# A change to a kernel

A Trainium2 kernel in raw Bass. Each change is traced through the code before it is run; then its result is given, and at the end why.

## The inputs

From the reference program:

~~~python
kernel_name = 'mk_hybrid_d1_jaxref_r4_891d67'
~~~

The reference program's inputs, by name, type and shape:

~~~text
L0_attn_a_x: float32 [8, 512, 256]
L0_attn_a_w_qkv: float32 [256, 3072]
L0_attn_a_w_out: float32 [1024, 256]
L0_attn_a_b_out: float32 [256]
L0_attn_b_w_aq: float32 [256, 8, 128]
L0_attn_b_w_ak: float32 [256, 8, 128]
L0_attn_b_w_av: float32 [256, 8, 128]
L0_attn_b_w_ao: float32 [8, 128, 256]
L0_ffn_norm_w: float32 [256]
L0_ffn_gate_w: float32 [8, 256]
L0_ffn_gate_b: float32 [8]
L0_ffn_mlp1_w: float32 [8, 512, 256]
L0_ffn_mlp1_b: float32 [8, 512]
L0_ffn_mlp2_w: float32 [8, 256, 256]
L0_ffn_mlp2_b: float32 [8, 256]
~~~

## The kernel

This version passes the check below. Parts that the changes do not touch are left out, as marked.

~~~python
from contextlib import ExitStack
import numpy as np
import concourse.bass as bass
from concourse import mybir
F32 = mybir.dt.float32
F32R = mybir.dt.float32r
I32 = mybir.dt.int32
U32 = mybir.dt.uint32
ALU = mybir.AluOpType
ACT = mybir.ActivationFunctionType
AX = mybir.AxisListType.X
NB, N, D = 8, 512, 256
TT = N // 128
NT = NB * TT
NU = NB * 8
E, HID = 8, 256
# ... lines 17 to 23 left out
EPS = float(np.finfo(np.float32).eps)
# ... lines 25 to 36 left out
def program(nc, T):
    ctx = ExitStack()
    def sem(name):
        return ctx.enter_context(nc.semaphore(name))
    def dram(name, shape):
        return nc.dram_tensor(name, shape, F32).ap()
    with ctx:
        def sb(name, shape, dt=F32, c=ctx):
            return c.enter_context(nc.sbuf_tensor(name, shape, dt))
# ... lines 46 to 56 left out
            return rows.rearrange("(p t) d -> p t d", p=128)
# ... lines 58 to 64 stand in the diff
        stage = sb("stage", [128, 2, 512])
        WO = sb("WO", [128, 8, D])
        bh = sb("bh", [128, 48], F32R)
        bl = sb("bl", [128, 48], F32R)
        w1 = sb("w1", [128, NT])
        w2 = sb("w2", [128, NT])
# ... lines 71 to 104 left out
        d_cst, v_mh, d_gw = sem("d_cst"), sem("v_mh"), sem("d_gw")
        d_wo = sem("d_wo")
        d_w1s, p_w1, d_w1o, d_w, d_w2 = (sem(n) for n in ("d_w1s", "p_w1", "d_w1o", "d_w", "d_w2"))
        r_ms, r_rk, r_op, r_sl, r_c = (sem(n) for n in ("r_ms", "r_rk", "r_op", "r_sl", "r_c"))
        d_sc, d_z, r_cn, r_tab, r_et, r_sel = (sem(n) for n in ("d_sc", "d_z", "r_cn", "r_tab", "r_et", "r_sel"))
        d_id, r_val, r_st, r_ls = (sem(n) for n in ("d_id", "r_val", "r_st", "r_ls"))
        d_g, f_x = [sem(f"d_g{i}") for i in range(4)], sem("f_x")
        a_whi, v_wlo = sem("a_whi"), sem("v_wlo")
        d_st = [sem(f"d_st{i}") for i in range(8)]
        d_b0, a_bh, v_bl, d_b1 = sem("d_b0"), sem("a_bh"), sem("v_bl"), sem("d_b1")
        class Phase:
            def __init__(self, s, nx):
                self.m_x, self.m_qk, self.m_v, self.m_s = (sem(n + s) for n in ("m_x", "m_qk", "m_v", "m_s"))
                self.m_t, self.m_o, self.m_y = (sem(n + s) for n in ("m_t", "m_o", "m_y"))
                self.m_h, self.m_lg = sem("m_h" + s), sem("m_lg" + s)
# ... lines 120 to 130 stand in the diff
                self.d_x = [sem(f"d_x{i}{s}") for i in range(nx)]
                self.d_h, self.d_r = sem("d_h" + s), sem("d_r" + s)
# ... lines 133 to 319 left out
        def places(e, ph, k, piece):
# ... lines 321 to 328 left out
            elif piece == 2:
                e.scalar_tensor_tensor(pl[:, 1, 0:n], v, 0.0, cst[:, C_PAD + off:C_PAD + off + n], ALU.is_equal,
                                       ALU.mult).then_inc(r_st, 1)
            elif piece == 3:
                e.tensor_scalar(w, v, -1.0, 0.0, ALU.add, ALU.max).then_inc(r_st, 1)
# ... lines 334 to 336 left out
            else:
                e.scalar_tensor_tensor(place[:, off:off + n], v, -1.0, pl[:, 1, 0:n], ALU.add, ALU.add).then_inc(r_ls, 1)
        def attention_a():
            c = ExitStack()
            def b(name, shape, dt=F32):
# ... lines 342 to 348 stand in the diff
                Wl = b("Wl", [128, 2, 3072], F32R)
# ... lines 350 to 361 left out
                X = b("X", [128, 3, TT, D])
                xn = b("xn", [128, TT, D])
                mn, rs, rc = (b(n, [128, 3, 4]) for n in ("mn", "rs", "rc"))
                sts, mvs, ves, rstds, hh, ss, r2, lg, v8, i8, if8, dv = gate_buffers(b)
# ... lines 366 to 379 left out
                def tensor(e):
# ... lines 381 to 494 left out
                    def outproj(bt, half):
# ... lines 496 to 509 left out
                        for t2 in range(2):
                            t = half * 2 + t2
                            for ch in range(8):
                                i = e.matmul(bank[7][:, t2 * 256:t2 * 256 + 256], OT[:, ch, t * 128:(t + 1) * 128],
# ... lines 514 to 520 stand in the diff
                            if bt < NB - 1:
                                e.wait_ge(v_v, 8 * bt + 15)
                        else:
                            e.wait_ge(q.a_hT, 2 * bt + 1)
                        turn4(hh, kc, q.m_h)
# ... lines 526 to 532 stand in the diff
                                             gw[:, kc], start=kc == 0, stop=kc == 1)
# ... lines 534 to 592 left out
                def scalar(e):
# ... lines 594 to 616 left out
                    def exps(h):
# ... lines 618 to 621 left out
                        for t in range(TT):
                            ps = P[:, pb, OFF[t]:OFF[t] + (t + 1) * 128]
                            i = e.activation(ps, ps, ACT.Exp, bias=mn[:, pb, t:t + 1], scale=-1.0,
                                             accum_out=rs[:, pb, t:t + 1])
# ... lines 626 to 634 left out
                    def heads(u):
                        e.wait_ge(q.m_o, u + 1)
                        if u == 0:
                            e.wait_ge(v_wlo, 12)
# ... lines 639 to 652 stand in the diff
                            e.wait_ge(q.m_lg, bt)
                        if kc == 0 and bt == 0:
                            e.wait_ge(d_w1o, 32 * E)
                        e.copy(hT[:, kc], bank[7][:]).then_inc(q.a_hT, 1)
                    def ratio(bt):
                        e.wait_ge(q.v_top, 11 * bt + 10)
                        e.activation(dv[:], dv[:], ACT.Exp).then_inc(q.a_ev, 1)
# ... lines 660 to 673 left out
                    e.copy(bh[:], stage[:, 0, 0:48]).then_inc(a_bh, 1)
                    high(2, 0)
                    for u in range(NU):
                        bt, p = divmod(u, 8)
                        nx = bt + 1 < NB
                        for hl in range(2):
                            h = 2 * u + hl
                            copy_p(h, 0)
                            copy_p(h, 1)
# ... lines 683 to 690 stand in the diff
                                high(u + 2 + hl, 1 - hl)
                            if p == 1 and nx:
                                x_high(bt + 1, hl)
                            if p == 3 and bt and hl:
                                gate_high(bt - 1, 0)
# ... lines 696 to 702 stand in the diff
                        cs = slice(cn * 512, (cn + 1) * 512)
# ... lines 704 to 706 left out
                    def stats(w, bt, t):
                        if t == 0 and w == 0:
                            e.wait_ge(q.d_x[bt % 3], 16 * (bt // 3) + 16)
                        elif t == 0:
                            e.wait_ge(q.v_x1, 2 * bt + 2)
                        e.bn_stats(sts[:, w, t], X[:, bt % 3, t]).then_inc(q.v_st[w], 1)
                    def gather_stats(w, bt):
# ... lines 714 to 717 left out
                    def normal(w, bt, t):
                        if t == 0:
                            e.wait_ge(q.p_rs[w], 2 * bt + 2)
                            if w == 0 and bt > 2:
                                e.wait_ge(q.d_r, 16 * bt - 32)
                            elif w:
                                e.wait_ge(q.m_x, turned(min(bt + 1, NB - 1), 1))
                                if bt > NB - 3:
# ... lines 726 to 742 stand in the diff
                                        ALU.subtract).then_inc(q.v_xT, 1)
# ... lines 744 to 756 left out
                    def maxima(h, t):
# ... lines 758 to 763 left out
                        e.tensor_tensor_reduce(out=P[:, pb, OFF[t]:OFF[t] + w], in0=score(h, t),
                                               in1=tab[:, 512 - w:512], scale=-SLOPES[h % 16], scalar=3e38, op0=ALU.add,
                                               op1=ALU.min, accum_out=mn[:, pb, t:t + 1]).then_inc(q.v_mx, 1)
# ... lines 767 to 771 left out
                    def residual(bt, half):
                        k = bt % 3
                        e.wait_ge(q.m_y, 2 * bt + half + 1)
                        e.wait_ge(p_xb, 4 * bt + 4)
                        xh = X[:, k, 2 * half:2 * half + 2]
# ... lines 777 to 782 stand in the diff
                        if bt:
                            if at in (15, 16, 17, 18):
                                stats(1, bt - 1, at - 15)
                            elif at == 19:
# ... lines 787 to 794 stand in the diff
                                top_two(e, q, 1, bt - 1, lg, v8, i8, if8, dv)
                            elif at == 50:
                                top_two(e, q, 2, bt - 1, lg, v8, i8, if8, dv)
# ... lines 798 to 845 left out
                    e.tensor_tensor(bl[:], stage[:, 0, 0:48], bh[:].bitcast(F32), ALU.subtract).then_inc(v_bl, 1)
                    e.memset(ones[:], 1.0)
# ... lines 848 to 853 stand in the diff
                        for hl in range(2):
# ... lines 855 to 868 left out
                            if p == 1 and nx:
# ... lines 870 to 895 stand in the diff
                    def copy_k(u):
                        bt, p = divmod(u - 2, 8)
                        if u == 0:
                            e.wait_ge(p_xb, 4)
                            e.wait_ge(p_qs, 4)
# ... lines 901 to 913 stand in the diff
                            e.wait_ge(d_sc, 128 * bt - 128)
# ... lines 915 to 926 left out
                    def scale(h):
                        e.wait_ge(q.v_rc, h + 1)
                        e.wait_ge(p_kd, 2 * min((h + 4) // 2, NU))
                        for t in range(TT):
                            w = (t + 1) * 128
                            ps = P[:, h % 3, OFF[t]:OFF[t] + w]
# ... lines 933 to 944 stand in the diff
                    e.wait_ge(d_cst, 32)
# ... lines 946 to 948 left out
# ... lines 949 to 955 stand in the diff
                    for u in range(NU):
                        bt, p = divmod(u, 8)
                        scale(2 * u + 1)
# ... lines 959 to 963 left out
                        else:
                            scale(2 * u + 2)
                        if p == 3 and bt:
# ... lines 967 to 978 stand in the diff
# ... lines 979 to 983 left out
# ... lines 984 to 990 stand in the diff
                    e.dma_start(cst[:], T["c_cst"]).then_inc(d_cst, 16)
                    e.dma_start(bout[:], T["b_out"].partition_broadcast(128)).then_inc(d_cst, 16)
                    e.dma_start(X[:, 0], T["x"][0].rearrange("(t p) d -> p t d", p=128)).then_inc(q.d_x[0], 16)
                    for n in range(12):
# ... lines 995 to 1001 stand in the diff
                        if n >= 8:
                            e.wait_ge(v_wlo, n - 7)
                        e.dma_start(OT[:, n % 8], T["qkv"][0][:, kc, cn * 512:(cn + 1) * 512]).then_inc(d_st[n % 8], 16)
                    e.dma_start(stage[:, 0, 0:48], T["mlp_b"]).then_inc(d_b0, 16)
# ... lines 1006 to 1009 left out
                    e.wait_ge(v_z, 1)
# ... lines 1011 to 1013 left out
                    for bt in range(NB):
# ... lines 1015 to 1022 left out
                        if bt == 0:
                            e.wait_ge(d_b1, 32)
                            for i, k in enumerate(W1_ORDER):
# ... lines 1026 to 1030 left out
                                e.dma_start(w1lD[:, k], stage[:].rearrange("p a b -> p (a b)")).then_inc(d_w1o, 16)
# ... lines 1032 to 1035 left out
        def attention_b(experts_finals, q_a):
            c = ExitStack()
            def b(name, shape, dt=F32):
                return sb(f"{name}_1", shape, dt, c)
# ... lines 1040 to 1045 stand in the diff
                tab = b("tab", [128, 3, 512])
                xn = b("xn", [128, TT, D])
# ... lines 1048 to 1052 left out
                yg = b("yg", [128, 4, 2, D])
                V = b("V", [128, 2, TT, 512])
                PT = b("PT", [128, 2, WIDE])
                xl = b("xl", [128, TT, D])
# ... lines 1057 to 1060 left out
                X = b("X", [128, 3, TT, D])
                OT = b("OT", [128, 8, 512])
                sts, mvs, ves, rstds, hh, ss, r2, lg, v8, i8, if8, dv = gate_buffers(b)
# ... lines 1064 to 1072 left out
                def tensor(e):
# ... lines 1074 to 1175 left out
                    def outproj(bt, half):
# ... lines 1177 to 1188 left out
                        for t2 in range(2):
                            t = half * 2 + t2
                            for ch in range(8):
                                i = e.matmul(bank[7][:, t2 * 256:t2 * 256 + 256], OT[:, ch, t * 128:(t + 1) * 128],
# ... lines 1193 to 1199 stand in the diff
                            e.wait_ge(q.a_hT, 2 * bt + 1)
                        turn4(hh, kc, q.m_h)
                    def gate_logits(bt):
                        e.wait_ge(q.a_hT, 2 * bt + 2)
# ... lines 1204 to 1263 left out
                def scalar(e):
# ... lines 1265 to 1281 left out
                    def exps(u, half):
# ... lines 1283 to 1287 left out
                        for t in (2 * half, 2 * half + 1):
                            ps = P[:, pb, OFF[t]:OFF[t] + (t + 1) * 128]
                            i = e.activation(ps, ps, ACT.Exp, bias=mn[:, pb, t:t + 1], scale=-1.0,
                                             accum_out=rs[:, pb, t:t + 1])
                        if half:
                            i.then_inc(q.a_exp, 1)
                    def scale(u):
# ... lines 1295 to 1307 left out
                    def heads(u):
                        e.wait_ge(q.m_o, u + 1)
# ... lines 1310 to 1328 stand in the diff
                    experts_over(e)
# ... lines 1330 to 1338 left out
                    for u in range(NU):
# ... lines 1340 to 1362 left out
                        if u + 1 < NU:
                            scale(u + 1)
# ... lines 1365 to 1379 stand in the diff
                        g, x = bt * TT + t, X[:, bt % 3, t]
                        if n == 0:
                            e.wait_ge(q.d_x[bt % 3], 16 * (bt // 3) + 16)
                            e.wait_ge(d_yg, 32 * bt + 32)
                        if j:
                            e.wait_ge(v_cb, 8 * bt + n)
                        e.scalar_tensor_tensor(x, yg[:, t, j], (w1, w2)[j][:, g:g + 1], x, ALU.mult,
# ... lines 1387 to 1393 stand in the diff
                    def gather_stats(w, bt):
# ... lines 1395 to 1398 left out
                    def normal(w, bt, t):
                        if t == 0:
                            e.wait_ge(q.p_rs[w], 2 * bt + 2)
                            if w == 0 and bt:
                                e.wait_ge(q.m_x, turned(bt - 1, 1))
                            elif w and bt:
# ... lines 1405 to 1419 stand in the diff
                                        ALU.subtract).then_inc(q.v_xT, 1)
# ... lines 1421 to 1443 left out
                    def residual(bt, half):
# ... lines 1445 to 1449 left out
                    def between(u, s):
                        bt, p = divmod(u, 8)
                        at = 7 * p + s
                        if bt:
                            if at in (5, 6):
                                stats(1, bt - 1, 2 * (at - 5))
                                stats(1, bt - 1, 2 * (at - 5) + 1)
                            elif at == 7:
                                gather_stats(1, bt - 1)
# ... lines 1459 to 1467 stand in the diff
                                route(e, q, 1, bt - 1, 0)
# ... lines 1469 to 1472 left out
                        if bt == NB - 1:
                            if at in AT_LIST:
                                listing(e, 1, 0, AT_LIST.index(at))
# ... lines 1476 to 1484 stand in the diff
                        if bt and bt + 1 < NB and at in (2, 3):
                            normal(0, bt + 1, 2 * (at - 2))
# ... lines 1487 to 1514 left out
                    for u in range(NU):
# ... lines 1516 to 1537 left out
                        if p == 0 and bt:
                            residual(bt - 1, 1)
                        between(u, 5)
# ... lines 1541 to 1547 stand in the diff
                        e.tensor_scalar(ves[:, w], mvs[:, w, :, 1], 1e-5, None, ALU.add).then_inc(q.p_rs[w], 1)
# ... lines 1549 to 1561 stand in the diff
                            e.wait_ge(q.a_q, 2 * (u - 1) + j + 1)
                            e.wait_ge(p_lo, 2 * (u - 1) + j + 1)
                        e.tensor_tensor(rf[:, j], rp[:, j, 0], rp[:, j, 1], ALU.add).then_inc(p_rf, 1)
# ... lines 1565 to 1578 left out
                    for u in range(NU):
# ... lines 1580 to 1588 left out
                        if p == 2 and bt == 0:
# ... lines 1590 to 1600 stand in the diff
                            for a in range(4):
# ... lines 1602 to 1605 left out
                        if p == 0 and bt > 1:
                            for n in range(4, 8):
# ... lines 1608 to 1615 stand in the diff
                    if bt > 2:
                        e.wait_ge(q.p_xs, bt - 2)
# ... lines 1618 to 1624 stand in the diff
                    e.wait_ge(q_a.m_y, 2 * NB)
# ... lines 1626 to 1631 left out
                    e.dma_start(tab[:], T["tab"][1]).then_inc(d_tab, 16)
                    fetch(e, 1)
                    fetch(e, 2)
                    for bt in range(1, NB):
                        if bt == NB - 1:
                            fetch_ids(e, 1, 0)
                        store(bt - 1)
                        if bt + 2 < NB:
                            fetch(e, bt + 2)
                            fetch_x(e, bt + 2)
                    return store
            return (tensor, scalar, vector, gpsimd, sync), q
        d_br, v_bz = sem("d_br"), sem("v_bz")
        d_y = [sem(f"d_y{i}") for i in range(2)]
        a_fx, v_fx, f_up, v_gl, a_sg, v_ac = (
            sem(n) for n in ("a_fx", "v_fx", "f_up", "v_gl", "a_sg", "v_ac"))
        f_a, a_at, f_dn, a_y = (sem(n) for n in ("f_a", "a_at", "f_dn", "a_y"))
        d_end, a_fin, v_fin, d_xr = (sem(n) for n in ("d_end", "a_fin", "v_fin", "d_xr"))
        def experts(ph, q):
# ... lines 1651 to 1653 left out
            BL = NB - 1
            def b(name, shape, dt=F32):
                return sb(f"{name}f_{ph}", shape, dt, c)
            with c:
# ... lines 1658 to 1691 left out
                def tensor(e, late):
# ... lines 1693 to 1754 left out
                    for a in range(NS):
# ... lines 1756 to 1769 left out
                        elif a == 14:
                            e.wait_ge(q.v_lg, NB)
# ... lines 1772 to 1774 left out
                            tally(e, ph, 1)
# ... lines 1776 to 1782 stand in the diff
                        e.wait_ge(f_x, T0 + a + 1)
# ... lines 1784 to 1786 left out
                    def gate(a):
# ... lines 1788 to 1790 left out
                        e.activation(sg[:, a % 2], gl[:, a % 2], ACT.Sigmoid, scale=ALPHA).then_inc(a_sg, 1)
# ... lines 1792 to 1817 left out
                    for a in range(NS):
# ... lines 1819 to 1823 left out
                        if a + 2 < NS:
# ... lines 1825 to 1831 stand in the diff
                            gate_high(BL, 1)
                        elif a == 12:
                            ratio(BL)
                    if last:
                        for bt in range(NB):
                            for t in range(TT):
                                g = bt * TT + t
                                if t == 0:
                                    e.wait_ge(d_st[bt], STAGED[bt] + 32)
# ... lines 1841 to 1847 stand in the diff
                        e.wait_ge(a_fx, T0 + a + 1)
                        e.tensor_tensor(XTl[:, k], src, XTh[:, k].bitcast(F32), ALU.subtract).then_inc(v_fx, 1)
                    def act(a):
# ... lines 1851 to 1856 left out
                        e.scalar_tensor_tensor(li[:, k], li[:, k], 1.0, gl[:, k], ALU.add, ALU.mult).then_inc(v_gl, 1)
# ... lines 1858 to 1868 left out
                    def behind(a):
                        if a == 0:
                            residual(BL, 1)
                        elif a == 1:
                            for t in range(TT):
                                stats(1, BL, t)
                            gather_stats(1, BL)
# ... lines 1876 to 1884 stand in the diff
                            route(e, q, ph, BL, 0)
# ... lines 1886 to 1927 left out
                def gpsimd(e, late):
                    deviation, mean_square, residual = late
# ... lines 1930 to 1936 left out
                    for a in range(NS):
                        if a + 6 < NS:
                            gather(e, ph, q, a + 6)
                        if a < 8:
                            put_ids(e, ph, BL - 1, a)
                        elif 16 <= a < 24:
# ... lines 1943 to 1951 stand in the diff
                    for k in range(2):
                        e.wait_ge(d_y[k], 16 * (ph + 1) * ((NS + 1 - k) // 2))
                def sync(e, store):
                    def flat(w):
                        return w.bitcast(F32).rearrange("p x k n -> p x (k n)")
                    if not last:
                        e.dma_start(flat(W1l[:]), w1lD).then_inc(d_w, 16)
                        e.dma_start(flat(W1h[:, W1_STAY:E]), w1hD[:, W1_STAY:E]).then_inc(d_w, 16)
                        e.dma_start(W2[:], T["w2"]).then_inc(d_w2, 16)
# ... lines 1961 to 2015 left out
        def _(e):
            late = first[0](e)
# ... lines 2018 to 2021 left out
        def _(e):
            late = first[1](e)
            second[1](e, late)
            late = third[1](e)
            fourth[1](e, late)
        @block.vector
        def _(e):
            late = first[2](e)
            second[2](e, late)
            late = third[2](e)
            fourth[2](e, late)
        @block.gpsimd
        def _(e):
            late = first[3](e)
            second[3](e, late)
            late = third[3](e)
            fourth[3](e, late)
        @block.sync
        def _(e):
            late = first[4](e)
            second[4](e, late)
            late = third[4](e)
# ... lines 2044 to 2075 left out
def kernel(**inputs):
# ... lines 2077 to 2084 left out
    arrays = dict(constants())
    arrays["x"] = g["attn_a_x"]
    arrays["qkv0"] = rows(g["attn_a_w_qkv"])
    arrays["qkv1"] = rows(_np.concatenate([g[f"attn_b_w_a{n}"].reshape(D, 1024) for n in "qkv"], axis=1))
# ... lines 2089 to 2095 stand in the diff
    arrays["w1"] = _np.ascontiguousarray(m1.transpose(3, 0, 2, 1).reshape(128, E, 4 * HID))
    m2 = g["ffn_mlp2_w"].reshape(E, D, 2, 128)
# ... lines 2098 to 2113 left out
~~~

## The check

Each version is built for the chip and then run in the instruction-level simulator with its race detector on. The run must end, and the outputs must be finite and agree with the reference within bounds. A version can fail by a data race, a semaphore race, a deadlock, NaN or inf, wrong values, a read of memory that it has not written, or a refusal by the build. The simulator fills memory that was never written with NaN and refuses most reads of bytes that still belong to an earlier tile.

## Change 1, to the kernel above

~~~diff
--- before.py
+++ after.py
@@ -58,7 +58,7 @@
         cst = sb("cst", [128, C_N])
         ident = cst[:, C_ID:C_ID + 128]
         bout = sb("bout", [128, D])
-        nw = sb("nw", [128, D])
+        nw = sb("nw", [128, 2])
         gw = sb("gw", [128, 2, E])
         gb = sb("gb", [128, E])
         mhalf = sb("mhalf", [128, TT])
@@ -120,11 +120,11 @@
                 self.a_xT, self.a_q, self.a_exp, self.a_pt = (sem(n + s) for n in ("a_xT", "a_q", "a_exp", "a_pt"))
                 self.a_o = sem("a_o" + s)
                 self.n_p = sem("n_p" + s)
-                self.a_ss, self.a_hT, self.a_ev = (sem(n + s) for n in ("a_ss", "a_hT", "a_ev"))
+                self.a_h, self.a_hT, self.a_ev = (sem(n + s) for n in ("a_h", "a_hT", "a_ev"))
                 self.v_xT, self.v_mx, self.v_rc = (sem(n + s) for n in ("v_xT", "v_mx", "v_rc"))
                 self.v_x1 = sem("v_x1" + s)
                 self.v_st = [sem("v_st0" + s), sem("v_st1" + s)]
-                self.v_xn, self.v_xl, self.v_h, self.v_lg = (sem(n + s) for n in ("v_xn", "v_xl", "v_h", "v_lg"))
+                self.v_xn, self.v_xl, self.v_lg = (sem(n + s) for n in ("v_xn", "v_xl", "v_lg"))
                 self.v_top, self.v_w = sem("v_top" + s), sem("v_w" + s)
                 self.p_rs = [sem("p_rs0" + s), sem("p_rs1" + s)]
                 self.p_r2, self.p_xs = sem("p_r2" + s), sem("p_xs" + s)
@@ -342,7 +342,7 @@
                 return sb(f"{name}_0", shape, dt, c)
             q = Phase("", 3)
             v_q, v_v, p_kd, p_xb, v_kz = (sem(n) for n in ("v_q", "v_v", "p_kd", "p_xb", "v_kz"))
-            v_z = sem("v_z")
+            v_z, v_gw, v_w1 = sem("v_z"), sem("v_gw"), sem("v_w1")
             d_tab, p_qs = sem("d_tab"), sem("p_qs")
             with c:
                 Wh = b("Wh", [128, 2, 3072], F32R)
@@ -514,7 +514,7 @@
                                              WO[:, ch], start=ch == 0, stop=ch == 7)
                         i.then_inc(q.m_y, 1)
                     def gate_turn(bt, kc):
-                        e.wait_ge(q.v_h, bt + 1)
+                        e.wait_ge(q.a_h, bt + 1)
                         if kc == 0:
                             e.wait_ge(q.v_x1, 2 * bt + 2)
                             e.wait_ge(q.v_xT, turned(min(bt + 2, NB - 1), 1))
@@ -526,7 +526,7 @@
                     def gate_logits(bt):
                         e.wait_ge(q.a_hT, 2 * bt + 2)
                         if bt == 0:
-                            e.wait_ge(d_gw, 48)
+                            e.wait_ge(v_gw, 1)
                         for t in range(TT):
                             for kc in range(2):
                                 i = e.matmul(bank[7][:, t * E:(t + 1) * E], hT[:, kc, t * 128:(t + 1) * 128],
@@ -639,14 +639,15 @@
                         if u > 7:
                             e.wait_ge(q.m_y, 2 * (u // 8))
                         e.copy(OT[:, u % 8], bank[6][:]).then_inc(q.a_o, 1)
-                    def squares(bt):
+                    def gate_in(bt):
                         e.wait_ge(q.v_xl, 4 * bt + 4)
+                        e.wait_ge(q.p_r2, 5 * bt + 5)
                         if bt:
                             e.wait_ge(q.d_h, 16 * bt)
                             e.wait_ge(q.m_h, 2 * bt)
                         for t in range(TT):
-                            i = e.activation(hh[:, t], xn[:, t], ACT.Square, accum_out=ss[:, t:t + 1])
-                        i.then_inc(q.a_ss, 1)
+                            i = e.activation(hh[:, t], xn[:, t], ACT.Copy, scale=r2[:, t:t + 1])
+                        i.then_inc(q.a_h, 1)
                     def gate_high(bt, kc):
                         e.wait_ge(q.m_h, 2 * bt + kc + 1)
                         if kc == 0 and bt:
@@ -683,8 +684,8 @@
                             if p == 5 and hl == 0 and bt:
                                 ratio(bt - 1)
                             copy_p(h, 2)
-                            if p == 2 and hl and bt:
-                                squares(bt - 1)
+                            if p == 3 and hl == 0 and bt:
+                                gate_in(bt - 1)
                             if h + 2 < 2 * NU:
                                 exps(h + 2)
                             if u + 2 + hl < NU:
@@ -696,7 +697,7 @@
                             if p == 4 and bt and hl == 0:
                                 gate_high(bt - 1, 1)
                         heads(u)
-                    return squares, gate_high, ratio
+                    return gate_in, gate_high, ratio
                 def vector(e):
                     def split(n):
                         cn, kc = SPLIT[n]
@@ -726,17 +727,6 @@
                                     e.wait_ge(q.d_r, 16 * bt)
                         e.tensor_scalar(xn[:, t], X[:, bt % 3, t], mvs[:, w, t, 0:1], rstds[:, w, t:t + 1],
                                         ALU.subtract, ALU.mult).then_inc((q.v_xn, q.v_xl)[w], 1)
-                    def gate_in(bt, t):
-                        if t == 0:
-                            e.wait_ge(q.p_r2, 2 * bt + 2)
-                            if bt == 0:
-                                e.wait_ge(d_gw, 48)
-                            else:
-                                e.wait_ge(q.d_h, 16 * bt)
-                                e.wait_ge(q.m_h, 2 * bt)
-                        i = e.scalar_tensor_tensor(hh[:, t], xn[:, t], r2[:, t:t + 1], nw[:], ALU.mult, ALU.mult)
-                        if t == TT - 1:
-                            i.then_inc(q.v_h, 1)
                     def x_low(bt, kc):
                         e.wait_ge(q.a_xT, turned(bt, kc))
                         e.tensor_tensor(xTl[:, bt % 2, kc], bank[7][:], xTh[:, bt % 2, kc].bitcast(F32),
@@ -777,6 +767,14 @@
                         e.tensor_tensor(xh, bank[7][:].rearrange("p (t d) -> p t d", t=2), xh,
                                         ALU.add).then_inc(q.v_x1, 1)
                     AT_LIST = (15, 16, 17, 22, 23, 24, 25, 26, 27, 28, 33, 34, 35, 36, 37, 38)
+                    def gate_norm():
+                        e.wait_ge(d_gw, 48)
+                        e.tensor_tensor(gw[:], gw[:], nw[:].rearrange("p (k a) -> p k a", a=1).broadcast_to([128, 2, E]),
+                                        ALU.mult).then_inc(v_gw, 1)
+                    def norm_w1(i):
+                        e.wait_ge(d_w1s, 16 * i + 16)
+                        for kc in range(2):
+                            e.tensor_scalar(stage[:, kc], stage[:, kc], nw[:, kc:kc + 1], None, ALU.mult).then_inc(v_w1, 1)
                     def between(u, s):
                         bt, p = divmod(u, 8)
                         at = 10 * p + s
@@ -787,8 +785,6 @@
                                 gather_stats(1, bt - 1)
                             elif at in (22, 23, 24, 25):
                                 normal(1, bt - 1, at - 22)
-                            elif at in (31, 32, 33, 34):
-                                gate_in(bt - 1, at - 31)
                             elif at == 48:
                                 top_two(e, q, 0, bt - 1, lg, v8, i8, if8, dv)
                             elif at == 49:
@@ -848,6 +844,7 @@
                     e.memset(Sz[:], 0.0)
                     e.memset(tk[:], 0.0)
                     invert(0)
+                    gate_norm()
                     for u in range(NU):
                         bt, p = divmod(u, 8)
                         nx = bt + 1 < NB
@@ -870,26 +867,28 @@
                                 x_low(bt + 1, hl)
                             if p == 0 and bt:
                                 residual(bt - 1, hl)
+                        if bt == 0:
+                            norm_w1(p)
                         between(u, 8)
                         between(u, 9)
-                    return residual, stats, gather_stats, normal, gate_in, (lg, v8, i8, if8, dv)
+                    return residual, stats, gather_stats, normal, (lg, v8, i8, if8, dv)
                 def gpsimd(e):
                     def deviation(w, bt):
                         e.wait_ge(q.v_st[w], 5 * bt + 5)
                         e.tensor_scalar(ves[:, w], mvs[:, w, :, 1], 1e-5, None, ALU.add).then_inc(q.p_rs[w], 1)
                         e.wait_ge(q.p_rs[w], 2 * bt + 1)
                         e.tensor_tensor(rstds[:, w], ves[:, w], mhalf[:], ALU.pow).then_inc(q.p_rs[w], 1)
-                    def add_bias(bt):
-                        e.wait_ge(q.v_xn, 4 * bt + 4)
-                        for t in range(TT):
-                            e.tensor_tensor(X[:, bt % 3, t], X[:, bt % 3, t], bout[:], ALU.add).then_inc(p_xb, 1)
+                    def add_bias(bt, t):
+                        if t == 0:
+                            e.wait_ge(q.v_xn, 4 * bt + 4)
+                        e.tensor_tensor(X[:, bt % 3, t], X[:, bt % 3, t], bout[:], ALU.add).then_inc(p_xb, 1)
                     def scale_q(n):
                         e.wait_ge(d_st[n], 16)
                         e.tensor_tensor(OT[:, n], OT[:, n], PT[:, n // 6, 0:512], ALU.mult).then_inc(p_qs, 1)
                     def split_w1(i):
                         k = W1_ORDER[i]
                         raw, H = stage[:].rearrange("p a b -> p (a b)"), W1h[:, k % W1_STAY]
-                        e.wait_ge(d_w1s, 16 * i + 16)
+                        e.wait_ge(v_w1, 2 * i + 2)
                         e.tensor_copy(H, raw).then_inc(p_w1, 1)
                         e.wait_ge(p_w1, 2 * i + 1)
                         e.tensor_tensor(raw.bitcast(F32R), raw, H.bitcast(F32), ALU.subtract).then_inc(p_w1, 1)
@@ -901,13 +900,11 @@
                         elif p == 1 and bt + 1 < NB:
                             e.wait_ge(q.p_rs[0], 2 * bt + 4)
                         elif p == 2 and bt > 0:
-                            e.wait_ge(q.p_rs[1], 2 * bt)
-                        elif p == 3 and bt > 0:
-                            e.wait_ge(q.p_r2, 2 * bt)
+                            e.wait_ge(q.p_r2, 5 * bt)
                         elif p == 4 and bt > 0:
                             e.wait_ge(q.p_xs, bt)
-                        elif p == 5 and bt + 1 < NB:
-                            e.wait_ge(p_xb, 4 * bt + 8)
+                        if 2 < p < 7 and bt + 1 < NB:
+                            e.wait_ge(p_xb, 4 * bt + 2 + p)
                         if p == 0 and bt > 1:
                             e.wait_ge(d_sc, 128 * bt - 192)
                         elif p == 1 and bt > 1:
@@ -933,12 +930,18 @@
                             i = e.tensor_tensor(ps, ps, rc[:, h % 3, t:t + 1].broadcast_to([128, w]), ALU.mult)
                         i.then_inc(q.n_p, 1)
                     def mean_square(bt):
-                        e.wait_ge(q.a_ss, bt + 1)
-                        e.tensor_scalar(ves[:, 1], ss[:], 1.0 / D, EPS, ALU.mult, ALU.add).then_inc(q.p_r2, 1)
-                        e.wait_ge(q.p_r2, 2 * bt + 1)
-                        e.tensor_tensor(r2[:], ves[:, 1], mhalf[:], ALU.pow).then_inc(q.p_r2, 1)
+                        e.wait_ge(q.p_rs[1], 2 * bt + 2)
+                        e.tensor_tensor(ss[:], mvs[:, 1, :, 1], rstds[:, 1], ALU.mult).then_inc(q.p_r2, 1)
+                        e.wait_ge(q.p_r2, 5 * bt + 1)
+                        e.tensor_tensor(ss[:], ss[:], rstds[:, 1], ALU.mult).then_inc(q.p_r2, 1)
+                        e.wait_ge(q.p_r2, 5 * bt + 2)
+                        e.tensor_scalar(ss[:], ss[:], EPS, None, ALU.add).then_inc(q.p_r2, 1)
+                        if bt:
+                            e.wait_ge(q.a_h, bt)
+                        e.wait_ge(q.p_r2, 5 * bt + 3)
+                        e.tensor_tensor(r2[:], ss[:], mhalf[:], ALU.pow).then_inc(q.p_r2, 2)
                     def residual(bt):
-                        e.wait_ge(q.v_h, bt + 1)
+                        e.wait_ge(q.a_h, bt + 1)
                         e.tensor_tensor(xn[:], X[:, bt % 3], xn[:], ALU.add).then_inc(q.p_xs, 1)
                     for i in range(16):
                         e.memset(PT[:, i // 8, 64 * (i % 8):64 * (i % 8) + 64], 0.125 / SLOPES[i])
@@ -949,7 +952,8 @@
                     scale_q(1)
                     scale_q(6)
                     scale_q(7)
-                    add_bias(0)
+                    for t in range(TT):
+                        add_bias(0, t)
                     copy_k(0)
                     copy_k(1)
                     scale(0)
@@ -967,12 +971,11 @@
                             residual(bt - 1)
                         if p == 1 and bt:
                             deviation(1, bt - 1)
-                        if p == 2 and bt:
                             mean_square(bt - 1)
                         if p == 0 and bt + 1 < NB:
                             deviation(0, bt + 1)
-                        if p == 4 and bt + 1 < NB:
-                            add_bias(bt + 1)
+                        if 1 < p < 6 and bt + 1 < NB:
+                            add_bias(bt + 1, p - 2)
                         if bt == 0:
                             split_w1(u)
                         if p == 7 and bt and bt + 1 < NB:
@@ -984,7 +987,7 @@
                     return deviation, mean_square, residual
                 def sync(e):
                     def store(bt):
-                        e.wait_ge(q.v_h, bt + 1)
+                        e.wait_ge(q.a_h, bt + 1)
                         e.dma_start(hDv[0][bt], hh[:]).then_inc(q.d_h, 16)
                         e.wait_ge(q.p_xs, bt + 1)
                         e.dma_start(rDv[0][bt], xn[:]).then_inc(q.d_r, 16)
@@ -995,7 +998,7 @@
                         cn, kc = SPLIT[n]
                         if n == 8:
                             e.dma_start(tab[:], T["tab"][0]).then_inc(d_tab, 16)
-                            e.dma_start(nw[:], T["norm_w"].partition_broadcast(128)).then_inc(d_gw, 16)
+                            e.dma_start(nw[:], T["norm_w"]).then_inc(d_gw, 16)
                             e.dma_start(gw[:], T["gate_wT"]).then_inc(d_gw, 16)
                             e.dma_start(gb[:], T["gate_b"].partition_broadcast(128)).then_inc(d_gw, 16)
                             e.dma_start(WO[:], T["wo"][0]).then_inc(d_wo, 16)
@@ -1040,6 +1043,7 @@
             q = Phase("b", 3)
             a_v, v_rp, p_rf, p_lo = sem("a_v"), sem("v_rp"), sem("p_rf"), sem("p_lo")
             d_tab, d_yg, v_cb = sem("d_tabb"), sem("d_yg"), sem("v_cb")
+            a_yw, p_cb = sem("a_yw"), sem("p_cb")
             q.p_lo = p_lo
             with c:
                 Qh, Ql, Kh, Kl = (b(f"q{i}", [128, 2, 512], F32R) for i in range(4))
@@ -1193,7 +1197,7 @@
                                              WO[:, ch], start=ch == 0, stop=ch == 7)
                         i.then_inc(q.m_y, 1)
                     def gate_turn(bt, kc):
-                        e.wait_ge(q.v_h, bt + 1)
+                        e.wait_ge(q.a_h, bt + 1)
                         if kc == 0:
                             e.wait_ge(q.v_x1, 2 * bt + 2)
                         else:
@@ -1310,19 +1314,27 @@
                         if u > 7:
                             e.wait_ge(q.m_y, 2 * (u // 8))
                         e.copy(OT[:, u % 8], bank[6][:]).then_inc(q.a_o, 1)
-                    def squares(bt):
+                    def gate_in(bt):
                         e.wait_ge(q.v_xl, 4 * bt + 4)
+                        e.wait_ge(q.p_r2, 5 * bt + 5)
                         if bt:
                             e.wait_ge(q.d_h, 16 * bt)
                             e.wait_ge(q.m_h, 2 * bt)
                         for t in range(TT):
-                            i = e.activation(hh[:, t], xl[:, t], ACT.Square, accum_out=ss[:, t:t + 1])
-                        i.then_inc(q.a_ss, 1)
+                            i = e.activation(hh[:, t], xl[:, t], ACT.Copy, scale=r2[:, t:t + 1])
+                        i.then_inc(q.a_h, 1)
                     def gate_high(bt, kc):
                         e.wait_ge(q.m_h, 2 * bt + kc + 1)
                         if kc == 0 and bt:
                             e.wait_ge(q.m_lg, bt)
                         e.copy(hT[:, kc], bank[7][:]).then_inc(q.a_hT, 1)
+                    def weigh(bt):
+                        e.wait_ge(d_yg, 32 * bt + 32)
+                        for t in range(TT):
+                            for j in range(2):
+                                g = bt * TT + t
+                                i = e.activation(yg[:, t, j], yg[:, t, j], ACT.Copy, scale=(w1, w2)[j][:, g:g + 1])
+                        i.then_inc(a_yw, 1)
                     def ratio(bt):
                         e.wait_ge(q.v_top, 11 * bt + 10)
                         e.activation(dv[:], dv[:], ACT.Exp).then_inc(q.a_ev, 1)
@@ -1365,15 +1377,17 @@
                         if p == 4 and bt:
                             ratio(bt - 1)
                         if p == 2 and bt:
-                            squares(bt - 1)
+                            gate_in(bt - 1)
                         if p == 3 and bt:
                             gate_high(bt - 1, 0)
+                        if p == 1 and bt + 2 < NB:
+                            weigh(bt + 2)
                         heads(u)
                         if p == 3 and bt:
                             gate_high(bt - 1, 1)
                         if p == 4 and nx:
                             x_high(bt + 1, 0)
-                    return squares, gate_high, ratio
+                    return gate_in, gate_high, ratio
                 def vector(e):
                     def combine(bt, n):
                         t, j = divmod(n, 2)
@@ -1387,7 +1401,10 @@
                                                ALU.add).then_inc(v_cb, 1)
                     def stats(w, bt, t):
                         if t == 0 and w == 0:
-                            e.wait_ge(v_cb, 8 * bt + 8)
+                            if bt < 2:
+                                e.wait_ge(v_cb, 8 * bt + 8)
+                            else:
+                                e.wait_ge(p_cb, 8 * bt - 8)
                         elif t == 0:
                             e.wait_ge(q.v_x1, 2 * bt + 2)
                         e.bn_stats(sts[:, w, t], X[:, bt % 3, t]).then_inc(q.v_st[w], 1)
@@ -1405,15 +1422,6 @@
                                 e.wait_ge(q.d_r, 16 * bt)
                         e.tensor_scalar((xn, xl)[w][:, t], X[:, bt % 3, t], mvs[:, w, t, 0:1], rstds[:, w, t:t + 1],
                                         ALU.subtract, ALU.mult).then_inc((q.v_xn, q.v_xl)[w], 1)
-                    def gate_in(bt, t):
-                        if t == 0:
-                            e.wait_ge(q.p_r2, 2 * bt + 2)
-                            if bt:
-                                e.wait_ge(q.d_h, 16 * bt)
-                                e.wait_ge(q.m_h, 2 * bt)
-                        i = e.scalar_tensor_tensor(hh[:, t], xl[:, t], r2[:, t:t + 1], nw[:], ALU.mult, ALU.mult)
-                        if t == TT - 1:
-                            i.then_inc(q.v_h, 1)
                     def x_low(bt, kc):
                         e.wait_ge(q.a_xT, turned(bt, kc))
                         e.tensor_tensor(xTl[:, kc], bank[7 - 7 * kc][:], xTh[:, kc].bitcast(F32),
@@ -1459,9 +1467,6 @@
                             elif at in (10, 11):
                                 normal(1, bt - 1, 2 * (at - 10))
                                 normal(1, bt - 1, 2 * (at - 10) + 1)
-                            elif at in (21, 22):
-                                gate_in(bt - 1, 2 * (at - 21))
-                                gate_in(bt - 1, 2 * (at - 21) + 1)
                             elif at in (29, 30, 31, 32, 33):
                                 top_two(e, q, at - 29, bt - 1, lg, v8, i8, if8, dv)
                             elif at == 37:
@@ -1476,9 +1481,7 @@
                             elif at in (40, 41, 42, 43, 44, 45):
                                 places(e, 1, 0, at - 40)
                         if bt + 2 < NB:
-                            if at in (34, 36, 39, 41, 43, 45, 46, 48):
-                                combine(bt + 2, (34, 36, 39, 41, 43, 45, 46, 48).index(at))
-                            elif at in (50, 51, 52, 53):
+                            if at in (50, 51, 52, 53):
                                 stats(0, bt + 2, at - 50)
                             elif at == 54:
                                 gather_stats(0, bt + 2)
@@ -1541,7 +1544,7 @@
                         between(u, 6)
                         if p == 4 and nx:
                             x_low(bt + 1, 0)
-                    return residual, stats, gather_stats, normal, gate_in, (lg, v8, i8, if8, dv)
+                    return residual, stats, gather_stats, normal, (lg, v8, i8, if8, dv)
                 def gpsimd(e):
                     def deviation(w, bt):
                         e.wait_ge(q.v_st[w], 5 * bt + 5)
@@ -1549,13 +1552,28 @@
                         e.wait_ge(q.p_rs[w], 2 * bt + 1)
                         e.tensor_tensor(rstds[:, w], ves[:, w], mhalf[:], ALU.pow).then_inc(q.p_rs[w], 1)
                     def mean_square(bt):
-                        e.wait_ge(q.a_ss, bt + 1)
-                        e.tensor_scalar(ves[:, 1], ss[:], 1.0 / D, EPS, ALU.mult, ALU.add).then_inc(q.p_r2, 1)
-                        e.wait_ge(q.p_r2, 2 * bt + 1)
-                        e.tensor_tensor(r2[:], ves[:, 1], mhalf[:], ALU.pow).then_inc(q.p_r2, 1)
+                        e.wait_ge(q.p_rs[1], 2 * bt + 2)
+                        e.tensor_tensor(ss[:], mvs[:, 1, :, 1], rstds[:, 1], ALU.mult).then_inc(q.p_r2, 1)
+                        e.wait_ge(q.p_r2, 5 * bt + 1)
+                        e.tensor_tensor(ss[:], ss[:], rstds[:, 1], ALU.mult).then_inc(q.p_r2, 1)
+                        e.wait_ge(q.p_r2, 5 * bt + 2)
+                        e.tensor_scalar(ss[:], ss[:], EPS, None, ALU.add).then_inc(q.p_r2, 1)
+                        if bt:
+                            e.wait_ge(q.a_h, bt)
+                        e.wait_ge(q.p_r2, 5 * bt + 3)
+                        e.tensor_tensor(r2[:], ss[:], mhalf[:], ALU.pow).then_inc(q.p_r2, 2)
                     def residual(bt):
-                        e.wait_ge(q.v_h, bt + 1)
+                        e.wait_ge(q.a_h, bt + 1)
                         e.tensor_tensor(xl[:], X[:, bt % 3], xl[:], ALU.add).then_inc(q.p_xs, 1)
+                    def combine(bt):
+                        e.wait_ge(q.d_x[bt % 3], 16 * (bt // 3) + 16)
+                        e.wait_ge(a_yw, bt - 1)
+                        for j in range(2):
+                            for t in range(TT):
+                                x = X[:, bt % 3, t]
+                                if j:
+                                    e.wait_ge(p_cb, 8 * (bt - 2) + t + 1)
+                                e.tensor_tensor(x, x, yg[:, t, j], ALU.add).then_inc(p_cb, 1)
                     def rope(u, j):
                         e.wait_ge(v_rp, 2 * u + j + 1)
                         if u:
@@ -1590,11 +1608,12 @@
                             deviation(0, 1)
                         if p == 1 and bt:
                             deviation(1, bt - 1)
+                            mean_square(bt - 1)
+                        if p == 5 and bt + 2 < NB:
+                            combine(bt + 2)
                         if u + 3 < NU:
                             rope(u + 3, 0)
                             rope(u + 3, 1)
-                        if p == 2 and bt:
-                            mean_square(bt - 1)
                         if p == 3 and bt:
                             residual(bt - 1)
                         if u == NU - 1:
@@ -1608,8 +1627,10 @@
                                 put_ids(e, 1, bt - 2, n)
                     return deviation, mean_square, residual
                 def fetch(e, bt):
-                    if bt:
+                    if 0 < bt < 3:
                         e.wait_ge(v_cb, 8 * bt)
+                    elif bt:
+                        e.wait_ge(p_cb, 8 * bt - 16)
                     for j in range(2):
                         e.dma_start(yg[:, :, j], chosen(0, j, bt)).then_inc(d_yg, 16)
                 def fetch_x(e, bt):
@@ -1618,7 +1639,7 @@
                     e.dma_start(X[:, bt % 3], rDv[0][bt]).then_inc(q.d_x[bt % 3], 16)
                 def sync(e):
                     def store(bt):
-                        e.wait_ge(q.v_h, bt + 1)
+                        e.wait_ge(q.a_h, bt + 1)
                         e.dma_start(hDv[1][bt], hh[:]).then_inc(q.d_h, 16)
                         e.wait_ge(q.p_xs, bt + 1)
                         e.dma_start(rDv[1][bt], xl[:]).then_inc(q.d_r, 16)
@@ -1776,7 +1797,7 @@
                         elif a == 27:
                             pick(e, ph, 1)
                 def scalar(e, late):
-                    squares, gate_high, ratio = late
+                    gate_in, gate_high, ratio = late
                     def x_high(a):
                         k = a % 2
                         src = bank[2][:, 0:256].rearrange("p (a b) -> p a b", a=2)
@@ -1825,7 +1846,7 @@
                             gate(a + 2)
                         y_copy(a)
                         if a == 4:
-                            squares(BL)
+                            gate_in(BL)
                         elif a == 7:
                             gate_high(BL, 0)
                         elif a == 8:
@@ -1841,7 +1862,7 @@
                                 y1 = rooms[bt][:, 1, t]
                                 e.activation(y1, y1, ACT.Copy, scale=w2[:, g:g + 1]).then_inc(a_fin, 1)
                 def vector(e, late):
-                    residual, stats, gather_stats, normal, gate_in, top = late
+                    residual, stats, gather_stats, normal, top = late
                     def x_low(a):
                         k = a % 2
                         src = bank[2][:, 0:256].rearrange("p (a b) -> p a b", a=2)
@@ -1876,9 +1897,6 @@
                         elif a == 3:
                             for t in range(TT):
                                 normal(1, BL, t)
-                        elif a == 6:
-                            for t in range(TT):
-                                gate_in(BL, t)
                         elif a in (9, 10, 11, 12):
                             top_two(e, q, a - 9, BL, *top)
                         elif a == 13:
@@ -1943,9 +1961,8 @@
                             put_ids(e, ph, BL, a - 16)
                         if a == 2:
                             deviation(1, BL)
-                        elif a == 5:
                             mean_square(BL)
-                        elif a == 8:
+                        elif a == 7:
                             residual(BL)
                         scatter(a)
                 def all_chosen(e):
@@ -2089,7 +2106,7 @@
     arrays["wo0"] = rows(g["attn_a_w_out"])
     arrays["wo1"] = rows(g["attn_b_w_ao"].reshape(1024, D))
     arrays["b_out"] = g["attn_a_b_out"]
-    arrays["norm_w"] = g["ffn_norm_w"]
+    arrays["norm_w"] = _np.ascontiguousarray(g["ffn_norm_w"].reshape(2, 128).T)
     arrays["gate_wT"] = rows(_np.ascontiguousarray(g["ffn_gate_w"].T))
     arrays["gate_b"] = g["ffn_gate_b"]
     m1 = g["ffn_mlp1_w"].reshape(E, HID, 2, D).transpose(0, 2, 1, 3).reshape(E, 2 * HID, 2, 128)
~~~

### Trace

1. Hunks in order.
- `nw` becomes [128, 2]; semaphores `a_ss`, `v_h` go and `a_h` arrives; `v_gw`, `v_w1` are new.
- Phase a tensor: `gate_turn` waits `a_h`; `gate_logits` waits `v_gw`.
- Phase a scalar: `squares` becomes `gate_in` (reads `xn`, `r2`, writes `hh`), moved to p 3, hl 0.
- Phase a vector: old `gate_in` removed; `gate_norm` (`gw`) and `norm_w1` (`stage`) added.
- Phase a gpsimd: `add_bias` per tile, `split_w1` waits `v_w1`, `copy_k` waits renumbered, `mean_square` from `mvs` and `rstds`, moved to p 1.
- Phase a sync: `store` waits `a_h`; `norm_w` is loaded as [128, 2].
- Phase b: the same `gate_in` and `mean_square` changes; `weigh` on scalar and `combine` on gpsimd with `a_yw`, `p_cb`; `stats` and `fetch` waits altered; `yg` and `X` touched.
- Experts: closures renamed, positions moved; host `norm_w` reshaped.

2. Norm weight folding. Is the index right? `g["ffn_norm_w"].reshape(2, 128).T` gives nw[p, kc] = w[128·kc + p]. `m1.transpose(3, 0, 2, 1)` gives p, expert, kc, column, so `stage[:, kc]` holds the 512 columns of chunk kc and `nw[:, kc:kc + 1]` matches. `gw` is [128, 2, E], and the broadcast view varies with p and kc only. The layout inside `rows` is left out. The algebra holds: h loses the weight, and both users of h gain it.

3. `gate_norm`. Are `nw` and `gw` present? `e.wait_ge(d_gw, 48)` covers three DMAs of 16. Sync issues them at n == 8, before the `d_b0` load on whose data the earlier `bl` instruction depends. Tensor's first `gate_logits` waits `v_gw` 1. The `gb` load is also behind this vector wait, so removing the wait in the old `gate_in` leaves no gap.

4. `norm_w1`. Trip i = 0: `d_w1s` 16, then two `v_w1` increments, and `split_w1(0)` waits 2. Trip 7: `d_w1s` 128, `v_w1` 16. Could gpsimd and vector wait on each other? Split u follows scale(2u+2) on gpsimd, whose wait is `p_kd` 2(u+3), so the key copies vector needs in unit u are already issued. The sync lines between stage loads are partly left out; the printed lines show no cycle.

5. `mean_square`. Increments are 1, 1, 1, 2, that is 5 per batch; internal waits are 5bt+1, +2, +3 and the reader waits 5bt+5. Batch 0: 1, 2, 3, then 5. Batch 7: 36, 37, 38, then 40. The last increment of 2 is unusual; the Trainium skill's overview states that compute semaphores go up by 1, but names no refusal of a larger step, so this stays a small doubt. `r2` is protected by `a_h` ≥ bt. `var·rstd²` is the mean square of the normalised row. Could vector overwrite `mvs[:, 1]` first? `copy_k` at p 2 waits `p_r2` 5bt, its `p_kd` feeds the scores, and `maxima` follows those scores, well before the next `gather_stats(1, ...)`.

6. `add_bias`. For batch bt+1, tile p-2 is added at p 2 to 5. `copy_k` waits 4bt+2+p: p 3 gives 4bt+5, one tile; p 6 gives 4bt+8, four tiles. For u = 0, divmod(-2, 8) is (-1, 6), so the wait is 4, already supplied by the four `add_bias(0, t)`. These counts agree.

7. Phase a `gate_in`. It waits `v_xl` 4bt+4, `p_r2`, `d_h`, `m_h`. It stands before `exps(h + 2)`, and nothing it needs comes from gpsimd's p 3: `mean_square` is at p 1. `store(bt-1)` and gpsimd `residual` follow it. No cycle.

8. Phase b counts for `combine`. combine(2) waits `a_yw` 1 and adds 8 to `p_cb`; stats(0, 2) waits 8·2-8 = 8; fetch(3) waits 8·3-16 = 8; combine(7) ends at 48. Within a batch the j = 1 add for tile t waits 8(bt-2)+t+1, which is its own j = 0 add. The numbers agree.

9. Phase b order of `weigh`. Its first line is `e.wait_ge(d_yg, 32 * bt + 32)`, and its call is `if p == 1 and bt + 2 < NB: weigh(bt + 2)`. The only printed increments of `d_yg` are in `fetch`, two DMAs of 16 each. At bt 0, p 1: weigh(2) needs 96, that is fetches 0, 1 and 2. Sync issues `fetch(e, 1)` and `fetch(e, 2)` ahead of its loop, and these wait `v_cb` 8 and 16 from vector's combines of batches 0 and 1, none of which waits for weigh(2). So weigh(2) passes.

10. Next trip, bt 1, p 1: weigh(3) needs `d_yg` ≥ 128, so fetch(3) must have been issued. Sync's lines are `for bt in range(1, NB):`, then `store(bt - 1)`, then `if bt + 2 < NB: fetch(e, bt + 2)`. fetch(3) therefore stands behind store(0). The first line of `store` is now `e.wait_ge(q.a_h, bt + 1)`, for store(0) `a_h` ≥ 1.

11. Who raises phase b's `a_h`? Only scalar's `gate_in`, called at `if p == 2 and bt: gate_in(bt - 1)`. gate_in(0) is called at bt 1, p 2, one unit after weigh(3) on the same engine. Can it overtake? Waits and instructions of scalar's stream are taken in order, and the Trainium skill's TensorE page calls ACT strict FIFO. Could another path supply fetch(3)? The loop is printed whole, and the calls ahead of it stop at batch 2; the left-out lines before it cannot hold fetch(3) without breaking the 32-per-batch count that weigh(2) relies on.

12. The ring: scalar waits in weigh(3) for `d_yg` 128; sync waits in store(0) for `a_h` 1; `a_h` 1 needs scalar to pass weigh(3). Before the change, `combine(3)` began at slot 34 of batch 1 on vector, after the p 2 and p 3 work that released store(0). Moving the first user of `yg` to p 1 closed the ring.

13. Remaining places. Expert calls keep a legal order: mean_square(BL) at a 2, gate_in(BL) at a 4, residual(BL) at a 7. ACTIVATE Copy with a per-partition scale is legal in SBUF. The phase b experts are never reached.

14. Weighing. Phase a shows no fault in the printed lines; the increment of 2 is a faint build doubt. The ring of step 12 is independent of timing and is met at unit 9 of phase b on every schedule. The forecast is a deadlock.

Verdict before the run: it deadlocks (chance of passing: 3 in 100).

### Result

The version deadlocked.

~~~text
DeadlockException: Deadlock detected!
simulate(): machine quiescent with 41 timeline(s) still parked — deadlock:
  core 0 I-11749: parked on SemWait { wait: SyncWait { sync_type: semaphore, id: 221, ant_name: Some("a_ptb"), wait_mode: sem_ge_imm, wait_value: Some(31), wait_reg: None }, receive_overhead_ns: 29 }
  core 0 I-23993: parked on SemWait { wait: SyncWait { sync_type: semaphore, id: 252, ant_name: Some("d_yg"), wait_mode: sem_ge_imm, wait_value: Some(128), wait_reg: None }, receive_overhead_ns: 8 }
~~~

## Trying a fix

Step 12 found this ring. `d_yg` at 128 is weigh(3)'s wait, four batches of 32; the `a_ptb` wait for 31 likely only follows. The excerpt shows two of 41 waits. `weigh` must follow gpsimd's p 3 `residual` and precede p 5's `combine`: p 4 does both.

~~~diff
--- before.py
+++ after.py
@@ -1381,5 +1381,5 @@
                         if p == 3 and bt:
                             gate_high(bt - 1, 0)
-                        if p == 1 and bt + 2 < NB:
+                        if p == 4 and bt + 2 < NB:
                             weigh(bt + 2)
                         heads(u)
~~~

At p 4, `gate_in(bt - 1)` is already issued and gpsimd's p 3 `residual` can raise `p_xs`, so `store` passes and `fetch(bt + 2)` follows. Gpsimd's `combine` at p 5 needs `a_yw` from p 4. No count or space total changes. The risk is a left-out wait that ties gpsimd's p 3 to scalar after p 4, or a race in later batches or the phase b experts, which the deadlock hid; both look unlikely. Chance of passing: 82 in 100.

The patched version passed the check.

The run confirms that the ring is gone and that no hidden fault met the check; the patched version was not run on a chip. The patch cures it by placing `weigh` three units later, behind the `gate_in` that store waits for. "`weigh` must follow" is too strong: fetch(3) itself waits `p_cb` 8, not store(0), so sync's order in that loop is another place where the ring could be cut. The `a_ptb` remark and the forecast's "unlikely" rested on left-out lines.

## Why change 1 failed

The deciding rule is in the code: a wait in an engine's in-order stream holds everything behind it, here the very `gate_in` that releases sync. Before the change vector's combine(3) came after its own `gate_in` at slots 21 and 22, so the same fetch order in sync was harmless. The hang guide in the Trainium skill lists unsatisfiable waits as a cause of hangs, so a chip would hang too.

The trace in hindsight. The forecast was right, and steps 10 to 12 decided it. Step 9 rested on left-out lines for fetch(0) and for vector's first combines; the park in weigh(3) fits weigh(2) having passed. The doubt in step 5 about `then_inc(q.p_r2, 2)` is settled for the check only: the build accepted it, and the patched version keeps it. Step 4's left-out sync lines hid no fault that the check met, since phase a also passes in the patched version.

To carry over. When the first use of a fetched buffer moves to an earlier unit or another engine, trace the fetch back along its issuing queue, and check that no wait ahead of it needs, directly or through another engine, an instruction later in the new user's own stream.
